# A change to a kernel

A Trainium2 kernel in raw Bass. Each change is traced through the code before it is run; then its result is given, and at the end why.

## The inputs

From the reference program:

~~~python
kernel_name = 'mk_conv_attn_hybrid_d2_conv_nhwc384_r4_f24f1f'
~~~

The reference program's inputs, by name, type and shape:

~~~text
x: float32 [32, 16, 16, 96]
L0_conv_w_qkv: float32 [96, 288]
L0_conv_b_qkv: float32 [288]
L0_conv_w_proj: float32 [96, 96]
L0_conv_b_proj: float32 [96]
L1_attn_qkv_w: float32 [96, 288]
L1_attn_qkv_b: float32 [288]
L1_attn_proj_w: float32 [96, 96]
L1_attn_proj_b: float32 [96]
L1_attn_lambda_k1: float32 [12, 8]
L1_attn_lambda_v1: float32 [12, 8]
L1_attn_lambda_k2: float32 [12, 8]
L1_attn_lambda_v2: float32 [12, 8]
L1_ffn_gate_w: float32 [96, 4]
L1_ffn_gate_b: float32 [4]
L1_ffn_w1: float32 [4, 96, 384]
L1_ffn_b1: float32 [4, 384]
L1_ffn_w2: float32 [4, 384, 96]
L1_ffn_b2: float32 [4, 96]
~~~

## The kernel

This version passes the check below. Parts that the changes do not touch are left out, as marked.

~~~python
from contextlib import ExitStack
import math
import numpy as np
import concourse.bass as bass
from concourse import mybir
F32 = mybir.dt.float32
F32R = mybir.dt.float32r
I32 = mybir.dt.int32
BF16 = mybir.dt.bfloat16
ALU = mybir.AluOpType
ACT = mybir.ActivationFunctionType
AX = mybir.AxisListType
B, HI, WI, C = 32, 16, 16, 96
WS = 8
NH, HD = 12, 8
T = WS * WS
TP = 2 * T
IM = 2
NB = B // IM
NI = HI * WI // TP
NP = IM * NI
N = IM * HI * WI
NIT = HI * WI
NW = N // T
# ... lines 25 to 31 stand in the diff
SCALE = HD ** -0.5
LAMBDA_INIT = 0.8 - 0.6 * math.exp(-0.3)
GN_EPS, LN_EPS = 1e-5, 1e-5
NE, HID = 4, 4 * C
CH = HID // 128
FT = 512
NFT = NB * N // FT
FP = FT // TP
NPA = NB * NP
# ... lines 41 to 46 stand in the diff
            return ctx.enter_context(nc.sbuf_tensor(name, shape, dt))
        def sem(name):
            return ctx.enter_context(nc.semaphore(name))
        ident = sb("ident", [128, 128])
        group_mean = sb("group_mean", [C, C])
        head_of = sb("head_of", [C, NH])
        head_rows = sb("head_rows", [NH, C])
# ... lines 54 to 60 left out
        minus_half = sb("minus_half", [128, NP])
        ln_eps = sb("ln_eps", [128, NP])
# ... lines 63 to 70 stand in the diff
        wproj1 = sb("wproj1", [C, C])
        bproj1 = sb("bproj1", [C + 1, C])
# ... lines 73 to 76 left out
        lam_in = sb("lam_in", [NH, 4, HD])
        lam_prod = sb("lam_prod", [NH, 2, HD])
        lam_sum = sb("lam_sum", [NH, 2])
        lam_exp = sb("lam_exp", [NH, 2])
        lam_dif = sb("lam_dif", [NH, 1])
        lam_keep = sb("lam_keep", [NH, 1])
# ... lines 83 to 87 left out
        h2T_all = sb("h2T_all", [C + 1, NB * N])
        scores = sb("scores", [128, NPA, NE])
        parts_room = sb("parts_room", [128, 2, PARTS * N // 2])
        parts = [parts_room[0:C, n, :].bitcast(BF16).rearrange("c (a n) -> c a n", a=PARTS) for n in range(2)]
        rest_room = sb("rest_room", [128, 2, N])
# ... lines 93 to 97 left out
        g_max, g_sum, g_rsum = [parts_room[:, 1, at:at + NPA] for at in range(2 * NPA * NE, 2 * NPA * NE + 3 * NPA, NPA)]
# ... lines 99 to 101 left out
        def sb1(name, shape, dt=F32):
            return phase1.enter_context(nc.sbuf_tensor(name, shape, dt))
        x_in = [sb1(f"x_in{u}", [128, NP, C]) for u in range(2)]
        x_res = [sb1(f"x_res{u}", [128, NP, C]) for u in range(2)]
        xT = sb1("xT", [C, N])
# ... lines 107 to 111 left out
        gn_spread = sb1("gn_spread", [C, IM])
        gn_var = sb1("gn_var", [C, IM])
# ... lines 114 to 121 stand in the diff
        probs = [sb1(f"probs{p}", [128, HP, TP]) for p in range(2)]
        o_sb = sb1("o_sb", [C, IM, 2 * NIT])
        o_rden = sb1("o_rden", [128, NI * NH])
        o_norm = sb1("o_norm", [128, NP * NH, HD])
        oT_sb = sb1("oT_sb", [C + 1, N])
# ... lines 127 to 132 left out
        h1T = [sb1(f"h1T{u}", [C + 1, N]) for u in range(2)]
# ... lines 134 to 144 left out
        h2T = sb1("h2T", [C + 1, N])
# ... lines 146 to 153 left out
        out_sb = [sb(f"out_sb{u}", [128, FP, C]) for u in range(2)]
        mix_dram = nc.dram_tensor("mix_dram", [NPA, NE, 128], F32, kind="Internal").ap()
        parts_dram = nc.dram_tensor("parts_dram", [2, 2, PARTS, C, N], BF16, kind="Internal").ap()
        ps = ctx.enter_context(nc.psum_tensor("ps", [128, 8, 512], F32))
        FRONT, TAIL_A, TAIL_B, OUT_B = 0, 1, 2, 7
        S_BANKS, P_BANKS = 3, 5
# ... lines 160 to 163 left out
        v_ps = ps[:, FRONT, 0:NW * HP * HD].rearrange("p (w a d) -> p w a d", w=NW, d=HD)
        s_ps = ps[:, S_BANKS:S_BANKS + 2, 0:HP * T].rearrange("p b (h s) -> p b h s", s=T)
        pT_ps = ps[:, P_BANKS:P_BANKS + 2, 0:3 * TP]
        max_ps = ps[KROWS:KROWS + MROWS, P_BANKS, 3 * TP:3 * TP + TP // 2].bitcast(BF16)
        o_ps = ps[0:C, OUT_B, :]
        oT1_ps = ps[:, TAIL_A, 0:NI * NH * 16].rearrange("p (h d) -> p h d", d=16)
# ... lines 170 to 172 left out
        kv_ps = [ps[:, bank, 0:NI * 2 * C].rearrange("p (q c) -> p q c", q=NI) for bank in (TAIL_A, TAIL_B)]
# ... lines 174 to 184 left out
        lam_loaded = sem("lam_loaded")
        weights_loaded = sem("weights_loaded")
        experts_loaded = sem("experts_loaded")
        x_loaded = [sem(f"x_loaded{u}") for u in range(2)]
        parts_stored = sem("parts_stored")
        packed_loaded = sem("packed_loaded")
        mix_stored = sem("mix_stored")
        mix_loaded = [sem(f"mix_loaded{u}") for u in range(2)]
        out_stored = [sem(f"out_stored{u}") for u in range(2)]
        pool_const = sem("pool_const")
        zeros_set = sem("zeros_set")
# ... lines 196 to 204 left out
        lam_col_copied = sem("lam_col_copied")
        wq1T_copied = sem("wq1T_copied")
# ... lines 207 to 213 stand in the diff
        gn_stat_step = sem("gn_stat_step")
        gn_stats_ready = sem("gn_stats_ready")
# ... lines 216 to 230 left out
        k_ready = sem("k_ready")
        k_part1 = sem("k_part1")
# ... lines 233 to 239 stand in the diff
        neg_max_ready = sem("neg_max_ready")
        max_part1 = sem("max_part1")
# ... lines 242 to 244 left out
        shifted_ready = sem("shifted_ready")
# ... lines 246 to 281 left out
        h2T_kept = sem("h2T_kept")
# ... lines 283 to 301 left out
        out_ready = sem("out_ready")
        blk = ctx.enter_context(nc.Block())
# ... lines 304 to 310 stand in the diff
            return k + (u + n) // 2, (u + n) % 2
        def flat_weights(n):
            pattern = ("p e n -> p (e n)", "p e c n -> p (e c n)")[n]
            parts_of = (up_parts, down_parts)[n]
            return [v.rearrange(pattern) for v in ((up_w, down_w)[n], parts_of[0][:], parts_of[1][:])]
        def schedule(eng, iteration, also=None):
            def one(b):
# ... lines 318 to 320 left out
            for b in range(2):
                one(b)
            with eng.Fori(1, NB // 2 - 1) as k:
                for u in range(2):
                    iteration(k, u, True, True, True, True, True)
            for b in range(NB - 2, NB + 1):
                one(b)
        @blk.sync
        def _(sp):
            def load(dst, src, s):
# ... lines 331 to 361 stand in the diff
            load_block(x_in[1], 0, 1, x_loaded[1])
            for n, a in enumerate((lk1, lv1, lk2, lv2)):
# ... lines 364 to 373 stand in the diff
            load(wqkv1[C:C + 1, :], b1a.rearrange("(a n) -> a n", a=1), weights_loaded)
            load(wproj1[:, :], wp1, weights_loaded)
            load(gate_w[0:C, :], gw, weights_loaded)
            load(gate_w[C:C + 1, :], gb.rearrange("(a n) -> a n", a=1), weights_loaded)
            sp.wait_ge(zeros_set, 3)
            load(bproj1[C:C + 1, :], bp1.rearrange("(a n) -> a n", a=1), weights_loaded)
            pack(0, 0)
            def fetch(k, u):
                met(sp)
                sp.wait_ge(x_kept, nth(k, u) - 2)
                sp.wait_ge(xT_ready, nth(k, u) - 2)
                load_block(x_in[u], k, u, x_loaded[u])
# ... lines 386 to 388 left out
            load(up_w[0:C, :, :], ew1.rearrange("e c n -> c e n"), experts_loaded)
            load(up_w[C:C + 1, :, :], eb1.rearrange("(a e) n -> a e n", a=1), experts_loaded)
            load(down_w[:, :, :, :].rearrange("p e c n -> p (e c) n"),
                 ew2.rearrange("e (c p) n -> p (e c) n", p=128), experts_loaded)
            sp.dma_start(down_b[:, :], eb2.rearrange("e n -> n e"), allow_slow_non_contiguous=True)\
                .then_inc(experts_loaded, 16)
            with sp.Fori(1, NB // 2 - 1) as k:
# ... lines 396 to 400 left out
            def store_mix(half):
                sp.wait_ge(mixT_copied, half + 1)
                sp.dma_start(mix_dram[half * NPA // 2:(half + 1) * NPA // 2, :, :].rearrange("t e n -> (t e) n"),
                             mixT[:, half, :]).then_inc(mix_stored, 16)
                sp.wait_ge(mix_stored, 16 * (half + 1))
            def load_mix(t, u):
                src = mix_dram[bass.ds(t * FP, FP), :, :].rearrange("(a t) e n -> a (t e n)", a=1)
                load(mix_rows[u][:, :, :, :].rearrange("p t e n -> p (t e n)"), src.broadcast_to([C, FP * NE * 128]),
# ... lines 409 to 421 stand in the diff
            for u in range(2):
                sp.wait_ge(scaled_step, 7 * (u + 1))
# ... lines 424 to 426 left out
            with sp.Fori(1, NFT // 2 - 1) as k:
                for u in range(2):
                    sp.wait_ge(scaled_step, 7 * nth(k, u))
                    load_mix(2 * k + u + 2, u)
                    store(k, u)
# ... lines 432 to 438 stand in the diff
            pool.memset(group_mean[:, :], 1.0 / GC).then_inc(pool_const, 1)
            pool.memset(head_of[:, :], 1.0).then_inc(pool_const, 1)
            pool.memset(head_rows[:, :], 1.0).then_inc(pool_const, 1)
            pool.memset(block[:, :], 1.0).then_inc(pool_const, 1)
            pool.memset(lower[:, :, :], 1.0).then_inc(pool_const, 1)
# ... lines 444 to 451 stand in the diff
            pool.affine_select(out=ident[:, :], in_=ident[:, :], compare_op=ALU.not_equal, fill=1.0, base=0,
                               pattern=[[-1, 128]], channel_multiplier=1).then_inc(pool_const, 1)
            groups = group_mean[:, :].rearrange("p (g c) -> p g c", c=GC)
            blocks = block[:, :].rearrange("p (h d) -> p h d", d=HD)
            keep(group_mean, groups, [[-GC, C // GC], [0, GC]], 0, 1, 0)
            keep(head_of, head_of[:, :], [[-HD, NH]], 0, 1, 0)
# ... lines 458 to 471 stand in the diff
            pool.memset(h1T[0][C:C + 1, :], 1.0).then_inc(consts_ready, 1)
            pool.memset(h1T[1][C:C + 1, :], 1.0).then_inc(consts_ready, 1)
            pool.memset(h2T[C:C + 1, :], 1.0).then_inc(consts_ready, 1)
            pool.memset(head_keys[:, :, :, :], 0.0).then_inc(kpad_step, 1)
# ... lines 476 to 482 stand in the diff
                pool.tensor_tensor(gn_rstd[:, :], gn_var[:, :], minus_half[0:C, 0:IM], ALU.pow)\
# ... lines 484 to 493 left out
            def input_parts(t, u):
                first, second = in_parts[u]
                pool.wait_ge(in_part1, t + 1)
                pool.tensor_tensor(second[:, :], h2T_all[:, bass.ds(t * FT, FT)], first[:, :].bitcast(F32),
                                   ALU.subtract).then_inc(in_part2, 1)
            def iteration(k, u, norm, project, attend, tail_a, tail_b):
                if project:
# ... lines 501 to 510 left out
                    ln_rstd(*after(k, u, -1), ln1_mv, ln1_var, ln1_rstd, ln1_mv_ready, ln1_var_ready, ln1_rstd_ready)
# ... lines 512 to 524 stand in the diff
            schedule(pool, iteration, lambda: (weight_second_part(0), weight_second_part(1)))
            iteration(NB // 2, 1, False, False, False, False, True)
            with pool.Fori(1, NFT // 2) as k:
                for u in range(2):
                    input_parts(2 * k + u, u)
# ... lines 530 to 536 stand in the diff
                last.then_inc(xT_ready, 1)
            def gmean(k, u):
# ... lines 539 to 549 left out
            def v_proj(k, u, half):
                pe.wait_ge(k_rest, nth(k, u))
                if half:
                    pe.wait_ge(v_copied, 2 * nth(k, u) - 1)
                wv = wqkv0[:, 2 * C:3 * C].rearrange("p (a b d) -> p a b d", b=2, d=HD)
                for w in range(half * NWI, (half + 1) * NWI):
                    for odd in range(2):
                        last = pe.matmul(v_ps[odd * T:(odd + 1) * T, w, :, :], xh[u][:, w * T:(w + 1) * T],
                                         wv[:, :, odd, :], start=True, stop=True)
                last.then_inc(v_ready, 1)
# ... lines 560 to 574 stand in the diff
                pe.wait_ge(max_part2, done + 1)
                pe.wait_ge(probs_ready, done)
                pe.transpose(max_ps, neg_max_parts[:, :], ident_b[:, :]).then_inc(max_ready, 1)
# ... lines 578 to 591 stand in the diff
                pe.wait_ge(probs_ready, done + 1)
                pe.wait_ge(v_copied, 2 * (2 * k + u) + p // NI + 1)
                if p % NI == 0:
                    pe.wait_ge(o_copied, IM * (2 * k + u) + p // NI)
                for w2 in range(2):
                    w = 2 * p + w2
                    at = (w % NWI) * T
                    for hp in range(HP):
                        g, r = hp % 3, hp // 3
                        last = pe.matmul(o_ps[g * VW:(g + 1) * VW, r * NIT + at:r * NIT + at + T],
                                         v_heads[u][:, w, hp, :], probs[p % 2][:, hp, w2 * T:(w2 + 1) * T],
                                         start=True, stop=True)
                last.then_inc(pv_done, 1)
            def oT1(k, u, im):
# ... lines 606 to 609 left out
                elif not (is_first(k) and u == 0):
                    pe.wait_ge(feat_ready, done - 1)
                for p in range(NI):
# ... lines 613 to 616 left out
            def oT2(k, u):
                pe.wait_ge(o_norm_ready, IM * nth(k, u))
                for p in range(NP):
                    last = pe.transpose(oT2_ps[:, p * TP:(p + 1) * TP],
                                        o_norm[:, p * NH:(p + 1) * NH, :].rearrange("p h d -> p (h d)"), ident[:, :])
# ... lines 622 to 633 left out
            def kv(k, u, im):
# ... lines 635 to 637 left out
                for p in range(NI):
                    at = (im * NI + p) * TP
                    last = pe.matmul(kv_ps[im][:, p, :], h1T[u][:, at:at + TP], wqkv1[:, C:3 * C],
                                     start=True, stop=True)
                last.then_inc(kv_ready, 1)
            def attn_sum(k, u):
                pe.wait_ge(feat_ready, IM * nth(k, u))
                for im in range(IM):
                    for p in range(NI):
                        f = feat[:, im * NI + p, :]
                        last = pe.matmul(attn_ps[:, im, :], f[:, C:2 * C], f[:, 0:C], start=p == 0, stop=p == NI - 1)
# ... lines 649 to 657 left out
            def y1(k, u):
                pe.wait_ge(fold_copied, nth(k, u))
                for p in range(NP):
                    last = pe.matmul(y1_ps[:, p, :], h1T[u][:, p * TP:(p + 1) * TP], fold_w[:, p // NI, :],
# ... lines 662 to 668 left out
            def gate(k, u):
                pe.wait_ge(h2T_copied, nth(k, u))
                for p in range(NP):
                    last = pe.matmul(gate_ps[:, p, :], h2T[:, p * TP:(p + 1) * TP], gate_w[:, :],
# ... lines 673 to 678 left out
            def up(t, u, n):
# ... lines 680 to 682 left out
                if is_first(t) and n == 0:
                    pe.wait_ge(weight_part2, 2)
                if n >= 4 or not is_first(t):
# ... lines 686 to 688 left out
            def iteration(k, u, norm, project, attend, tail_a, tail_b):
                n, j, a, b = after(k, u, 2), after(k, u, 1), after(k, u, -1), after(k, u, -2)
                def when(there, step, *args):
                    if there:
                        step(*args)
                when(attend, scores_of, k, u, 0)
                when(tail_b, kv, *b, 1)
                when(project, v_proj, *j, 0)
# ... lines 697 to 700 left out
                when(project, v_proj, *j, 1)
# ... lines 702 to 724 left out
                when(tail_a, h1_transpose, *a)
                when(tail_b, gate, *b)
# ... lines 727 to 733 stand in the diff
            pe.wait_ge(consts_ready, 6)
            pe.wait_ge(wqk0_ready, 1)
# ... lines 736 to 753 left out
            def down(t, n):
                e, c = n // CH, n % CH
                pe.wait_ge(hidden_part2, t * NE * CH + n + 1)
                if c == 0 and (e >= 2 or not is_first(t)):
# ... lines 758 to 761 left out
            def final(t, u):
                pe.wait_ge(scaled_step, 7 * (t + 1))
                if not is_first(t):
# ... lines 765 to 768 left out
            def mix_transpose(half):
                pe.wait_ge(g_mix_ready, half + 1)
                pe.transpose(mixT_ps, g_mix[:, half * 128:(half + 1) * 128], ident[:, :]).then_inc(mixT_ready, 1)
# ... lines 772 to 806 left out
            with pe.Fori(1, NFT // 2) as k:
                for u in range(2):
                    tile(2 * k + u, u, False)
            for n in range(NE * CH - LAG, NE * CH):
                down(NFT - 1, n)
            final(NFT - 1, 1)
        @blk.scalar
        def _(act):
# ... lines 815 to 829 left out
            def copy_v(k, u, half):
                act.wait_ge(v_ready, 2 * (2 * k + u) + half + 1)
                if not is_first(k):
                    act.wait_ge(pv_done, NP * (nth(k, u) - 2))
                ws = slice(half * NWI, (half + 1) * NWI)
                for odd in range(2):
                    last = act.activation(v_heads[u][odd * T:(odd + 1) * T, ws, :, odd * 16:odd * 16 + HD],
                                          v_ps[odd * T:(odd + 1) * T, ws, :, :], ACT.Copy)
                last.then_inc(v_copied, 1)
            def pack_max(k, u, p):
                act.wait_ge(max_ready, NP * (2 * k + u) + p + 1)
                act.activation(q_packed[u][KROWS:KROWS + MROWS, :, p * TP:(p + 1) * TP],
                               max_ps.unsqueeze(1).broadcast_to([MROWS, HP, TP]), ACT.Copy).then_inc(max_packed, 1)
            def exp_probs(k, u, p):
                done = NP * (2 * k + u) + p
                act.wait_ge(shifted_ready, done + 1)
                if not (is_first(k) and u == 0 and p < 2):
                    act.wait_ge(pv_done, done - 1)
                act.activation(probs[p % 2][:, :, :].rearrange("p (b h) t -> p b (h t)", b=2), pT_ps, ACT.Exp,
                               scale=SCALE).then_inc(probs_ready, 1)
            def copy_o(k, u, im):
                done = IM * (2 * k + u) + im
                act.wait_ge(pv_done, NI * (done + 1))
                if not (is_first(k) and u == 0):
# ... lines 854 to 859 left out
            def copy_h1T(k, u):
                act.wait_ge(h1T_ready, nth(k, u))
                if not is_first(k):
# ... lines 863 to 869 stand in the diff
            def exp_kv(k, u, im):
                done = IM * (2 * k + u) + im
                act.wait_ge(kv_neg_ready, done + 1)
                act.wait_ge(feat_ready, IM * (2 * k + u))
                pairs = slice(im * NI, (im + 1) * NI)
# ... lines 875 to 879 left out
            def copy_h2T(k, u):
                act.wait_ge(h2T_ready, nth(k, u))
                act.wait_ge(gate_ready, nth(k, u) - 1)
                act.wait_ge(h2T_kept, nth(k, u) - 1)
                act.activation(h2T[0:C, :], h2T_ps, ACT.Copy).then_inc(h2T_copied, 1)
# ... lines 885 to 891 stand in the diff
            def exp_gate(group):
                act.wait_ge(g_shift_ready, group + 1)
                pairs = GATE_GROUPS[group]
                act.activation(g_exp[:, pairs, :], g_shift[:, pairs, :], ACT.Exp).then_inc(g_exp_ready, 1)
            def iteration(k, u, norm, project, attend, tail_a, tail_b):
                n, j, a, b = after(k, u, 2), after(k, u, 1), after(k, u, -1), after(k, u, -2)
                drained = tail_a and not attend
                def when(there, step, *args):
                    if there:
                        step(*args)
                when(tail_a, exp_probs, *a, 3)
                when(tail_b, exp_kv, *b, 0)
                when(project, second_part, *j, 0)
                when(project, second_part, *j, 1)
                when(project, copy_v, *j, 0)
                when(tail_b, exp_kv, *b, 1)
                when(attend, pack_max, k, u, 0)
                when(project, copy_v, *j, 1)
# ... lines 910 to 921 left out
                when(project, keep_x, *j)
# ... lines 923 to 946 left out
            def tile(t, u):
                for n in range(NE * CH):
                    act.wait_ge(up_ready, t * NE * CH + n + 1)
                    if n >= 4 or not is_first(t):
# ... lines 951 to 953 left out
                    if is_first(t) and n == 1:
                        copy_aproj(*last_block)
                    if is_first(t) and n == 7:
# ... lines 957 to 959 left out
                    if n == 3 and not (isinstance(t, int) and (t == 0 or t == NFT - 1)):
# ... lines 961 to 965 left out
            act.wait_ge(h2T_kept, NB)
            tile(1, 1)
            with act.Fori(1, NFT // 2 - 1) as k:
                for u in range(2):
                    tile(2 * k + u, u)
            tile(NFT - 2, 0)
            tile(NFT - 1, 1)
        @blk.vector
        def _(dve):
# ... lines 975 to 984 left out
            def gn_spread_of(k, u):
# ... lines 986 to 990 left out
                dve.tensor_tensor(gn_sq[:, :], gn_dif[:, :], gn_dif[:, :], ALU.mult).then_inc(gn_sq_ready, 1)
# ... lines 992 to 996 left out
            def gn_apply(k, u):
                dve.wait_ge(gn_rstd_ready, nth(k, u))
                if not is_first(k):
                    dve.wait_ge(v_ready, 2 * (nth(k, u) - 2))
                for im in range(IM):
                    cols = slice(im * NIT, (im + 1) * NIT)
                    last = dve.tensor_scalar(xh[u][0:C, cols], xT[:, cols], gn_mean[:, im:im + 1],
                                             gn_rstd[:, im:im + 1], ALU.subtract, ALU.mult)
                last.then_inc(xh_ready, 1)
            def rest_of(k, u, s):
                dve.wait_ge((q_part1, k_part1)[s], nth(k, u))
# ... lines 1008 to 1022 stand in the diff
                dve.wait_ge(max_part2, done)
                dve.tensor_reduce(neg_max[:, :].rearrange("p (b h) -> p b h", b=2), s_ps, AX.X, ALU.max, negate=True)\
                    .then_inc(neg_max_ready, 1)
            def max_parts(k, u, p):
# ... lines 1027 to 1029 left out
                dve.tensor_copy(neg_max_parts[:, 0:NH], neg_max[:, :]).then_inc(max_part1, 1)
                dve.wait_ge(max_part1, done + 1)
                dve.tensor_tensor(neg_max_parts[:, NH:2 * NH], neg_max[:, :], neg_max_parts[:, 0:NH], ALU.subtract)\
                    .then_inc(max_part2, 1)
            def normalise(k, u, im):
                done = IM * (2 * k + u) + im
                dve.wait_ge(oT1_ready, done + 1)
                dve.reciprocal(o_rden[:, :], oT1_ps[:, :, HD]).then_inc(o_rden_ready, 1)
                dve.wait_ge(o_rden_ready, done + 1)
                dve.wait_ge(oT2_ready, nth(k, u) - 1)
                dve.tensor_tensor(o_norm[:, im * NI * NH:(im + 1) * NI * NH, :], oT1_ps[:, :, 0:HD],
                                  o_rden[:, :].unsqueeze(2).broadcast_to([128, NI * NH, HD]), ALU.mult)\
# ... lines 1042 to 1055 left out
            def norm1(k, u):
                dve.wait_ge(ln1_rstd_ready, nth(k, u))
                dve.wait_ge(h1T_ready, nth(k, u) - 1)
                for p in range(NP):
                    last = dve.tensor_scalar(h1[:, p, :], t1[u][:, p, :], ln1_mv[:, p, 0:1], ln1_rstd[:, p:p + 1],
                                             ALU.subtract, ALU.mult)
                last.then_inc(h1_ready, 1)
            def kv_negative(k, u, im):
# ... lines 1064 to 1066 left out
                dve.tensor_scalar(kv_neg[:, im * NI:(im + 1) * NI, :], kv_ps[im], 0.0, None, ALU.min)\
                    .then_inc(kv_neg_ready, 1)
            def features(k, u, im):
                pairs = slice(im * NI, (im + 1) * NI)
# ... lines 1071 to 1074 left out
            def mask_attn(k, u):
                dve.wait_ge(attn_ready, nth(k, u))
                dve.wait_ge(aproj_ready, nth(k, u) - 1)
                dve.tensor_tensor(attn_sb[:, :, :], attn_ps, attn_mask[:, :].unsqueeze(1).broadcast_to([C, IM, C]),
                                  ALU.mult).then_inc(attn_masked, 1)
            def copy_fold(k, u):
                dve.wait_ge(fold_ready, nth(k, u))
                dve.wait_ge(y1_ready, nth(k, u) - 1)
                dve.tensor_tensor(fold_w[:, :, :], fold_ps, bproj1[:, :].unsqueeze(1).broadcast_to([C + 1, IM, C]),
                                  ALU.add).then_inc(fold_copied, 1)
            def residual2(k, u):
                pair = (2 * k + u) * NP
                dve.wait_ge(y1_ready, nth(k, u))
                dve.tensor_tensor(t2_all[:, bass.ds(pair, NP), :], y1_ps, t1[u][:, :, :], ALU.add).then_inc(t2_ready, 1)
                met(dve)
                dve.wait_ge(t2_ready, nth(k, u))
                for p in range(NP):
                    last = dve.bn_stats(ln2_stats[:, p, :], t2_all[:, bass.ds(pair + p, 1), :].rearrange("p a c -> p (a c)"))
# ... lines 1093 to 1098 left out
            def norm2(k, u):
# ... lines 1100 to 1102 left out
                for p in range(NP):
                    last = dve.tensor_scalar(h2[:, p, :],
                                             t2_all[:, bass.ds(pair + p, 1), :].rearrange("p a c -> p (a c)"),
                                             ln2_mv[:, p, 0:1], ln2_rstd[:, p:p + 1], ALU.subtract, ALU.mult)
                last.then_inc(h2_ready, 1)
            def copy_gate(k, u):
                dve.wait_ge(gate_ready, nth(k, u))
                dve.tensor_copy(scores[:, bass.ds((2 * k + u) * NP, NP), :], gate_ps).then_inc(gate_copied, 1)
# ... lines 1111 to 1115 left out
            def over_experts(v):
                return v.unsqueeze(2).broadcast_to([*v.shape, NE])
# ... lines 1118 to 1123 left out
            def gate_softmax(group):
# ... lines 1125 to 1128 left out
                link(dve.tensor_tensor(g_prob[:, pairs, :], g_exp[:, pairs, :], over_experts(g_rsum[:, pairs]),
                                       ALU.mult))
            def gate_compare(group):
                pairs = GATE_GROUPS[group]
                prob = g_prob[:, pairs, :]
                others = prob.unsqueeze(2).broadcast_to([*prob.shape[:2], NE, NE])
                own = prob.unsqueeze(3).broadcast_to([*prob.shape[:2], NE, NE])
                link(dve.tensor_tensor(g_above[:, pairs, :, :], others, own, ALU.is_gt))
                link(dve.tensor_tensor(g_equal[:, pairs, :, :], others, own, ALU.is_equal))
            def gate_rank(group):
# ... lines 1139 to 1141 left out
                low = lower[:, :, :].rearrange("p a b -> p (a b)").unsqueeze(1).broadcast_to(list(ge.shape))
                link(dve.tensor_tensor(ge, ge, low, ALU.mult))
                link(dve.tensor_tensor(ga, ga, ge, ALU.add))
                link(dve.tensor_reduce(g_rank[:, pairs, :], g_above[:, pairs, :, :], AX.X, ALU.add))
            def gate_shares(group):
                pairs = GATE_GROUPS[group]
                mix = g_mix[:, :].rearrange("p (n e) -> p n e", e=NE)[:, pairs, :]
                link(dve.scalar_tensor_tensor(mix, g_rank[:, pairs, :], 1.5, g_prob[:, pairs, :], ALU.is_lt, ALU.mult))
# ... lines 1150 to 1152 left out
                dve.tensor_tensor(mix, mix, over_experts(g_rsum[:, pairs]), ALU.mult).then_inc(g_mix_ready, 1)
            def copy_mix(half):
                dve.wait_ge(mixT_ready, half + 1)
                dve.tensor_copy(mixT[:, half, :], mixT_ps).then_inc(mixT_copied, 1)
            def iteration(k, u, norm, project, attend, tail_a, tail_b):
                n, j, a, b = after(k, u, 2), after(k, u, 1), after(k, u, -1), after(k, u, -2)
                drained = tail_a and not attend
                def when(there, step, *args):
                    if there:
                        step(*args)
# ... lines 1163 to 1185 left out
                when(tail_b, norm2, *b)
                when(attend, max_parts, k, u, 3)
# ... lines 1188 to 1198 stand in the diff
            dve.wait_ge(setup_step, 2)
            for u in range(2):
# ... lines 1201 to 1212 stand in the diff
                                       wqkv0[:, s * C:(s + 1) * C].rearrange("p (a b d) -> p b d a", b=2, d=HD))
            last.then_inc(wqk0_ready, 1)
# ... lines 1215 to 1218 left out
            dve.tensor_tensor(offsets_sq[:, :], offsets_f[:, :], offsets_f[:, :], ALU.mult).then_inc(offs_sq_ready, 1)
            dve.wait_ge(lam_loaded, 16 * 4)
            dve.tensor_tensor(lam_prod[:, :, :], lam_in[:, 0:4:2, :], lam_in[:, 1:4:2, :], ALU.mult)\
# ... lines 1222 to 1237 left out
            dve.wait_ge(gauss_ready, 1)
            dve.scalar_tensor_tensor(attn_mask[:, :], gauss[:, :], lam_col[:, 0:1], block[:, :], ALU.mult, ALU.mult)\
# ... lines 1240 to 1246 stand in the diff
            def mix_expert(t, k, u, e):
                acc = y_acc[u][:, :].rearrange("p (t n) -> p t n", n=TP)
# ... lines 1249 to 1254 left out
                dve.scalar_tensor_tensor(acc if e == 0 else scaled,
                                         down_ps[e % 2].rearrange("p (t n) -> p t n", n=TP), down_b[:, e:e + 1],
                                         mix_rows[u][:, :, e, :], ALU.add, ALU.mult).then_inc(scaled_step, 1)
                if e:
                    dve.wait_ge(scaled_step, 7 * t + 2 * e)
                    dve.tensor_tensor(acc, acc, scaled, ALU.add).then_inc(scaled_step, 1)
                    dve.wait_ge(scaled_step, 7 * t + 2 * e + 1)
# ... lines 1262 to 1268 stand in the diff
                dve.wait_ge(hidden_part1, t * NE * CH + n + 1)
                dve.wait_ge(hidden_ready, t * NE * CH + n + 1)
                if n >= 4 or not is_first(t):
# ... lines 1272 to 1313 left out
            with dve.Fori(1, NFT // 2) as k:
                for u in range(2):
                    tile(2 * k + u, k, u, False)
            mix_expert(NFT - 1, NFT // 2 - 1, 1, NE - 1)
            finish_tile(NFT - 1, NFT // 2 - 1, 1)
# ... lines 1319 to 1335 left out
~~~

## The check

Each version is built for the chip and then run in the instruction-level simulator with its race detector on. The run must end, and the outputs must be finite and agree with the reference within bounds. A version can fail by a data race, a semaphore race, a deadlock, NaN or inf, wrong values, a read of memory that it has not written, or a refusal by the build. The simulator fills memory that was never written with NaN and refuses most reads of bytes that still belong to an earlier tile.

## Change 1, to the kernel above

~~~diff
--- before.py
+++ after.py
@@ -25,7 +25,8 @@
 NWI = NIT // T
 HP = NH // 2
 PARTS = 3
-SLOTS = 6
+PRODUCTS = ((0, 0), (0, 1), (0, 2), (1, 0), (1, 1), (2, 0))
+SLOTS = len(PRODUCTS)
 KROWS = 2 * SLOTS * HD
 MROWS = 2 * NH
 GC = C // 32
@@ -41,6 +42,7 @@
 LAG = 3
 GATE_GROUPS = (slice(0, NPA - 2 * NP), slice(NPA - 2 * NP, NPA))
 VW = 32
+X_LOADS = 4
 def build(nc, x, w0, b0, wp0, bp0, w1a, b1a, wp1, bp1, lk1, lv1, lk2, lv2, gw, gb, ew1, eb1, ew2, eb2, out):
     with ExitStack() as ctx:
         def sb(name, shape, dt=F32):
@@ -63,8 +65,7 @@
         wqkv0 = sb("wqkv0", [C + 1, 3 * C])
         wqk0 = sb("wqk0", [C + 1, 2, C])
         ident_b = sb("ident_b", [128, 128], BF16)
-        pair_rows = sb("pair_rows", [KROWS, 2])
-        head_keys = sb("head_keys", [MROWS, HP, 2, T], BF16)
+        head_keys = sb("head_keys", [MROWS, 2, HP, T], BF16)
         wproj0 = sb("wproj0", [C + 1, C])
         wqkv1 = sb("wqkv1", [C + 1, 3 * C])
         wq1T = sb("wq1T", [C, C + 1])
@@ -114,8 +115,7 @@
         gn_rstd = sb1("gn_rstd", [C, IM])
         xh = [sb1(f"xh{u}", [C + 1, N]) for u in range(2)]
         q_packed = [sb1(f"q_packed{u}", [KROWS + MROWS, HP, N], BF16) for u in range(2)]
-        k_packed = sb1("k_packed", [KROWS, HP, N], BF16)
-        k_split = [sb1(f"k_split{u}", [KROWS + MROWS, HP, NW, 2, T], BF16) for u in range(2)]
+        k_split = [sb1(f"k_split{u}", [KROWS + MROWS, 2, HP, NW, T], BF16) for u in range(2)]
         v_heads = [sb1(f"v_heads{u}", [128, NW, HP, VW]) for u in range(2)]
         neg_max = sb1("neg_max", [128, NH])
         neg_max_parts = sb1("neg_max_parts", [128, MROWS], BF16)
@@ -207,7 +207,6 @@
         wqk0_ready = sem("wqk0_ready")
         kpad_step = sem("kpad_step")
         kpad_loaded = sem("kpad_loaded")
-        h2T_ones = sem("h2T_ones")
         ident_ready = sem("ident_ready")
         xT_ready = sem("xT_ready")
         xT_copied = sem("xT_copied")
@@ -233,7 +232,7 @@
         k_rest = sem("k_rest")
         k_part2 = sem("k_part2")
         k_part3 = sem("k_part3")
-        k_split_ready = sem("k_split_ready")
+        k_cleared = sem("k_cleared")
         v_ready = sem("v_ready")
         v_copied = sem("v_copied")
         scores_ready = sem("scores_ready")
@@ -304,7 +303,7 @@
         def nth(k, u):
             return 2 * k + u + 1
         def met(eng):
-            eng.wait_ge(pool_const, 22)
+            eng.wait_ge(pool_const, 19)
         def is_first(t):
             return isinstance(t, int) and t == 0
         def after(k, u, n):
@@ -331,31 +330,29 @@
                 sp.dma_start(dst, src).then_inc(s, 16)
             def load_block(dst, k, u, s):
                 for im in range(IM):
-                    for wr in range(NI):
-                        for wc in range(2):
-                            src = x[bass.ds(IM * (2 * k + u) + im, 1), wr * WS:(wr + 1) * WS, wc * WS:(wc + 1) * WS, :]
-                            load(dst[wc * T:(wc + 1) * T, im * NI + wr, :], src.rearrange("b i j c -> (b i) j c"), s)
+                    for wc in range(NI):
+                        src = x[bass.ds(IM * (2 * k + u) + im, 1), :, wc * WS:(wc + 1) * WS, :]
+                        load(dst[:, im * NI + wc, :], src.rearrange("b i j c -> (b i) j c"), s)
             def pack(k, u):
                 n = nth(k, u)
                 for s, part3 in enumerate((q_part3, k_part3)):
                     if s == 1:
                         if not is_first(k):
                             sp.wait_ge(shifted_ready, NP * (n - 2))
-                        if not (is_first(k) and u == 0):
-                            sp.wait_ge(k_split_ready, n - 1)
+                        else:
+                            sp.wait_ge(k_cleared, u + 1)
                     sp.wait_ge(part3, n)
                     sp.dma_start(parts_dram[u, s, :, :, :].rearrange("a c n -> c a n"), parts[s][:, :, :])\
                         .then_inc(parts_stored, 16)
                 sp.wait_ge(parts_stored, 32 * n)
-                half = SLOTS * HD
-                for s, dst in enumerate((q_packed[u], k_packed)):
-                    for part, slot, count in ((0, 0, 3), (1, 3, 2), (2, 5, 1)):
-                        for odd in range(2):
-                            src = parts_dram[u, s, :, odd * C // 2:(odd + 1) * C // 2, :]\
-                                .rearrange("a (d h) n -> a d (h n)", d=HD)
-                            src = src[part:part + 1].broadcast_to([count, HD, HP * N]) if s == 0 else src[0:count]
-                            at = odd * half + slot * HD
-                            load(dst[at:at + count * HD, :, :].rearrange("p h n -> p (h n)"), src, packed_loaded)
+                q_src, k_src = [parts_dram[u, s, :, :, :].rearrange("a (e h) n -> a e (h n)", h=HP) for s in range(2)]
+                for slot, (q_part, k_part) in enumerate(PRODUCTS):
+                    at = slot * 2 * HD
+                    load(q_packed[u][at:at + 2 * HD, :, :].rearrange("p h n -> p (h n)"), q_src[q_part], packed_loaded)
+                    for odd in range(2):
+                        own = slice(at + odd * HD, at + (odd + 1) * HD)
+                        load(k_split[u][own, odd, :, :, :].rearrange("p h w s -> p (h w s)"),
+                             k_src[k_part, odd * HD:(odd + 1) * HD, :], packed_loaded)
             load_block(x_in[0], 0, 0, x_loaded[0])
             load(wqkv0[0:C, :], w0, wqkv0_loaded)
             load(wqkv0[C:C + 1, :], b0.rearrange("(a n) -> a n", a=1), wqkv0_loaded)
@@ -364,10 +361,9 @@
                 load(lam_in[:, n, :], a, lam_loaded)
             sp.wait_ge(kpad_step, 3)
             for u in range(2):
-                for hp in range(HP):
-                    one = head_keys[:, hp, :, :].rearrange("p b s -> p (b s)").unsqueeze(1)
-                    load(k_split[u][KROWS:KROWS + MROWS, hp, :, :, :].rearrange("p w b s -> p w (b s)"),
-                         one.broadcast_to([MROWS, NW, 2 * T]), kpad_loaded)
+                for w in range(NW):
+                    load(k_split[u][KROWS:KROWS + MROWS, :, :, w, :].rearrange("p b h s -> p (b h) s"),
+                         head_keys[:, :, :, :].rearrange("p b h s -> p (b h) s"), kpad_loaded)
             load(wproj0[0:C, :], wp0, weights_loaded)
             load(wproj0[C:C + 1, :], bp0.rearrange("(a n) -> a n", a=1), weights_loaded)
             load(wqkv1[0:C, :], w1a, weights_loaded)
@@ -409,13 +405,11 @@
                      mix_loaded[u])
             def store(k, u):
                 sp.wait_ge(out_ready, nth(k, u))
-                for im in range(2):
-                    for wc in range(2):
-                        for wr in range(2):
-                            dst = out[bass.ds(2 * (2 * k + u) + im, 1), wr * WS:(wr + 1) * WS,
-                                      wc * WS:(wc + 1) * WS, :]
-                            sp.dma_start(dst.rearrange("b i j c -> (b i) j c"),
-                                         out_sb[u][wc * T:(wc + 1) * T, im * NI + wr, :]).then_inc(out_stored[u], 16)
+                for im in range(IM):
+                    for wc in range(NI):
+                        dst = out[bass.ds(IM * (2 * k + u) + im, 1), :, wc * WS:(wc + 1) * WS, :]
+                        sp.dma_start(dst.rearrange("b i j c -> (b i) j c"), out_sb[u][:, im * NI + wc, :])\
+                            .then_inc(out_stored[u], 16)
             store_mix(0)
             load_mix(0, 0)
             load_mix(1, 1)
@@ -432,7 +426,7 @@
             for u in range(2):
                 store(NFT // 2 - 1, u)
             for u in range(2):
-                sp.wait_ge(out_stored[u], 16 * 8 * (NFT // 2))
+                sp.wait_ge(out_stored[u], 16 * X_LOADS * (NFT // 2))
         @blk.gpsimd
         def _(pool):
             pool.memset(ident[:, :], 0.0).then_inc(pool_const, 1)
@@ -444,8 +438,7 @@
             pool.iota(offsets[:, :], pattern=[[-1, C]], base=0, channel_multiplier=1).then_inc(pool_const, 1)
             pool.memset(minus_half[:, :], -0.5).then_inc(pool_const, 1)
             pool.memset(ln_eps[:, :], LN_EPS).then_inc(pool_const, 1)
-            pool.memset(pair_rows[:, :], 1.0).then_inc(pool_const, 1)
-            pool.wait_ge(pool_const, 10)
+            pool.wait_ge(pool_const, 9)
             def keep(t, view, pattern, base, mult, n):
                 pool.affine_select(out=view, in_=view, compare_op=ALU.is_ge, fill=0.0, base=base,
                                    pattern=pattern, channel_multiplier=mult).then_inc(pool_const, 1)
@@ -458,14 +451,12 @@
             keep(head_rows, head_rows[:, :], [[1, C]], 0, -HD, 0)
             keep(block, blocks, [[-HD, NH], [0, HD]], 0, 1, 0)
             keep(lower, lower[:, :, :], [[1, NE], [-1, NE]], -1, 0, 0)
-            keep(pair_rows, pair_rows[:, 0:1], [[0, 1]], KROWS // 2 - 1, -1, 0)
-            keep(pair_rows, pair_rows[:, 1:2], [[0, 1]], -KROWS // 2, 1, 0)
-            pool.wait_ge(pool_const, 18)
+            pool.wait_ge(pool_const, 15)
             keep(group_mean, groups, [[GC, C // GC], [0, GC]], GC - 1, -1, 0)
             keep(head_of, head_of[:, :], [[HD, NH]], HD - 1, -1, 0)
             keep(head_rows, head_rows[:, :], [[-1, C]], HD - 1, HD, 0)
             keep(block, blocks, [[HD, NH], [0, HD]], HD - 1, -1, 0)
-            pool.wait_ge(pool_const, 22)
+            pool.wait_ge(pool_const, 19)
             pool.memset(xh[0][C:C + 1, :], 1.0).then_inc(consts_ready, 1)
             pool.memset(xh[1][C:C + 1, :], 1.0).then_inc(consts_ready, 1)
             pool.memset(oT_sb[C:C + 1, :], 1.0).then_inc(consts_ready, 1)
@@ -476,7 +467,7 @@
             for part in range(2):
                 pool.wait_ge(kpad_step, part + 1)
                 pool.affine_select(out=head_keys[:, :, :, :], in_=head_keys[:, :, :, :], compare_op=ALU.not_equal,
-                                   fill=1.0, base=-part * NH, pattern=[[-2, HP], [-1, 2], [0, T]],
+                                   fill=1.0, base=-part * NH, pattern=[[-1, 2], [-2, HP], [0, T]],
                                    channel_multiplier=1).then_inc(kpad_step, 1)
             def gn_rstd_of(k, u):
                 pool.wait_ge(gn_var_ready, nth(k, u))
@@ -512,13 +503,12 @@
                 if tail_b:
                     kb, ub = after(k, u, -2)
                     pool.wait_ge(h2T_copied, nth(kb, ub))
-                    pool.tensor_copy(h2T_all[0:C, bass.ds((2 * kb + ub) * N, N)], h2T[0:C, :]).then_inc(h2T_kept, 1)
+                    pool.tensor_copy(h2T_all[:, bass.ds((2 * kb + ub) * N, N)], h2T[:, :]).then_inc(h2T_kept, 1)
             def weight_second_part(n):
                 w, first, second = flat_weights(n)
                 pool.wait_ge(weight_part1, n + 1)
                 pool.tensor_tensor(second, w, first.bitcast(F32), ALU.subtract).then_inc(weight_part2, 1)
             gn_rstd_of(0, 0)
-            pool.memset(h2T_all[C:C + 1, :], 1.0).then_inc(h2T_ones, 1)
             third_part(0, 0, 0)
             third_part(0, 0, 1)
             gn_rstd_of(0, 1)
@@ -530,7 +520,7 @@
         @blk.tensor
         def _(pe):
             def x_transpose(k, u):
-                pe.wait_ge(x_loaded[u], 16 * 2 * NP * (k + 1))
+                pe.wait_ge(x_loaded[u], 16 * X_LOADS * (k + 1))
                 pe.wait_ge(v_copied, 2 * (nth(k, u) - 1))
                 for p in range(NP):
                     last = pe.transpose(xT_ps[:, p * TP:(p + 1) * TP], x_in[u][:, p, :], ident[:, :])
@@ -560,15 +550,14 @@
             def scores_of(k, u, p):
                 done = NP * (2 * k + u) + p
                 if p == 0:
-                    pe.wait_ge(k_split_ready, nth(k, u))
-                    pe.wait_ge(packed_loaded, 16 * 12 * nth(k, u))
+                    pe.wait_ge(packed_loaded, 16 * 3 * SLOTS * nth(k, u))
                 pe.wait_ge(neg_max_ready, done)
-                for w2 in range(2):
-                    w = 2 * p + w2
-                    for hp in range(HP):
+                for hp in range(HP):
+                    for w2 in range(2):
+                        w = 2 * p + w2
                         last = pe.matmul(s_ps[w2 * T:(w2 + 1) * T, hp // 3, 2 * (hp % 3):2 * (hp % 3) + 2, :],
                                          q_packed[u][0:KROWS, hp, w * T:(w + 1) * T],
-                                         k_split[u][0:KROWS, hp, w, :, :], start=True, stop=True)
+                                         k_split[u][0:KROWS, :, hp, w, :], start=True, stop=True)
                 last.then_inc(scores_ready, 1)
             def max_transpose(k, u, p):
                 done = NP * (2 * k + u) + p
@@ -578,14 +567,15 @@
             def shifted_scores(k, u, p):
                 pe.wait_ge(max_packed, NP * (2 * k + u) + p + 1)
                 if is_first(k) and u == 0 and p == 0:
-                    pe.wait_ge(kpad_loaded, 16 * 2 * HP)
+                    pe.wait_ge(kpad_loaded, 16 * 2 * NW)
                 for hp in range(HP):
                     for w2 in range(2):
                         w = 2 * p + w2
                         at = (hp % 3) * TP + w2 * T
-                        last = pe.matmul(pT_ps[:, hp // 3, at:at + T],
-                                         k_split[u][:, hp, w, :, :].rearrange("p b s -> p (b s)"),
-                                         q_packed[u][:, hp, w * T:(w + 1) * T], start=True, stop=True)
+                        for odd in range(2):
+                            last = pe.matmul(pT_ps[odd * T:(odd + 1) * T, hp // 3, at:at + T],
+                                             k_split[u][:, odd, hp, w, :],
+                                             q_packed[u][:, hp, w * T:(w + 1) * T], start=True, stop=True)
                 last.then_inc(shifted_ready, 1)
             def pv(k, u, p):
                 done = NP * (2 * k + u) + p
@@ -727,7 +717,7 @@
                 when(norm, k_proj, *n)
                 when(attend, shifted_scores, k, u, 3)
                 when(tail_a, kv, *a, 0)
-            pe.wait_ge(pool_const, 22)
+            pe.wait_ge(pool_const, 19)
             x_transpose(0, 0)
             gmean(0, 0)
             gvar(0, 0)
@@ -863,7 +853,7 @@
                     act.wait_ge(y1_ready, nth(k, u) - 2)
                 act.activation(h1T[u][0:C, :], h1T_ps, ACT.Copy).then_inc(h1T_copied, 1)
             def keep_x(k, u):
-                act.wait_ge(x_loaded[u], 16 * 2 * NP * (k + 1))
+                act.wait_ge(x_loaded[u], 16 * X_LOADS * (k + 1))
                 if not is_first(k):
                     act.wait_ge(t1_ready, nth(k, u) - 2)
                 act.activation(x_res[u][:, :, :], x_in[u][:, :, :], ACT.Copy).then_inc(x_kept, 1)
@@ -885,7 +875,6 @@
             def input_part(t, u):
                 if is_first(t):
                     act.wait_ge(h2T_kept, 2)
-                    act.wait_ge(h2T_ones, 1)
                 if not (isinstance(t, int) and t < 2):
                     act.wait_ge(up_ready, (t - 1) * NE * CH)
                 act.activation(in_parts[u][0][:, :], h2T_all[:, bass.ds(t * FT, FT)], ACT.Copy).then_inc(in_part1, 1)
@@ -1008,15 +997,6 @@
                 dve.wait_ge((q_part3, k_part3)[s], nth(k, u) - 1)
                 dve.tensor_tensor(rest[s][:, :], qk_ps, parts[s][:, 0, :], ALU.subtract)\
                     .then_inc((q_rest, k_rest)[s], 1)
-            def split_keys(k, u):
-                dve.wait_ge(packed_loaded, 16 * 12 * nth(k, u))
-                if not is_first(k):
-                    dve.wait_ge(shifted_ready, NP * (nth(k, u) - 2))
-                src = k_packed[:, :, :].rearrange("p h (w s) -> p (h w) s", s=T)
-                dst = k_split[u][0:KROWS, :, :, :, :].rearrange("p h w b s -> p (h w) b s")
-                for odd in range(2):
-                    last = dve.tensor_scalar(dst[:, :, odd, :], src, pair_rows[:, odd:odd + 1], None, ALU.mult)
-                last.then_inc(k_split_ready, 1)
             def maxima(k, u, p):
                 done = NP * (2 * k + u) + p
                 dve.wait_ge(scores_ready, done + 1)
@@ -1188,11 +1168,13 @@
                 when(tail_a, norm1, *a)
                 when(drained, gate_rank, 0)
                 when(norm, rest_of, *n, 0)
-                when(project, split_keys, *j)
                 when(tail_b, copy_gate, *b)
                 when(drained, gate_shares, 0)
                 when(norm, rest_of, *n, 1)
                 when(tail_a, kv_negative, *a, 0)
+            def clear_keys(u):
+                dve.memset(k_split[u][0:KROWS, :, :, :, :].rearrange("p b h w s -> p (b h w s)").bitcast(F32), 0.0)\
+                    .then_inc(k_cleared, 1)
             for u in range(2):
                 dve.memset(v_heads[u][:, :, :, :], 0.0).then_inc(setup_step, 1)
             dve.memset(bproj1[:, :], 0.0).then_inc(zeros_set, 1)
@@ -1201,12 +1183,14 @@
                 for odd in range(2):
                     last = dve.memset(v_heads[u][odd * T:(odd + 1) * T, :, :, odd * 16 + HD:odd * 16 + HD + 1], 1.0)
                 last.then_inc(zeros_set, 1)
-            dve.wait_ge(pool_const, 22)
+            clear_keys(0)
+            dve.wait_ge(pool_const, 19)
             gn_stats_of(0, 0)
             gn_spread_of(0, 0)
             gn_var_of(0, 0)
             dve.wait_ge(consts_ready, 6)
             gn_apply(0, 0)
+            clear_keys(1)
             dve.wait_ge(wqkv0_loaded, 32)
             for s in range(2):
                 last = dve.tensor_copy(wqk0[:, s, :].rearrange("p (b d a) -> p b d a", b=2, d=HD),
@@ -1240,7 +1224,6 @@
                 .then_inc(setup_step, 1)
             dve.wait_ge(setup_step, 6)
             rest_of(0, 1, 0)
-            split_keys(0, 0)
             rest_of(0, 1, 1)
             schedule(dve, iteration)
             dve.wait_ge(experts_loaded, 16 * 4)
@@ -1262,7 +1245,7 @@
             def finish_tile(t, k, u):
                 dve.wait_ge(final_ready, t + 1)
                 if not isinstance(t, int) or t >= 2:
-                    dve.wait_ge(out_stored[u], 16 * 8 * k)
+                    dve.wait_ge(out_stored[u], 16 * X_LOADS * k)
                 dve.tensor_tensor(out_sb[u][:, :, :], final_ps, t2_all[:, bass.ds(t * FP, FP), :], ALU.add)\
                     .then_inc(out_ready, 1)
             def hidden_rest(t, n):
~~~

### Trace

1. The diff in order.
 - Constants: PRODUCTS gives SLOTS = 6; X_LOADS = 4.
 - `pair_rows` and `k_packed` go; `head_keys` becomes [24, 2, 6, 64]; `k_split` becomes [120, 2, 6, 8, 64].
 - Semaphores: `h2T_ones` and `k_split_ready` go, `k_cleared` comes.
 - `pool_const` totals fall from 22 to 19.
 - SP: `load_block`, `pack`, kpad loads and `store` are reshaped.
 - Pool: two selects are dropped, the `head_keys` pattern changes, and `h2T_all` is copied with its ones row.
 - PE: new `packed_loaded` total, loop order, and pT matmuls split by `odd`.
 - ACT: `x_loaded` and `h2T_ones` waits change.
 - DVE: `split_keys` is removed, `clear_keys` is added, and the `out_stored` total changes.

2. `pool_const`. Six memsets through `lower`, the iota, `minus_half` and `ln_eps` make 9. The `ident` select makes 10 and five `keep` calls make 15. Four more make 19. The waits at 9, 15 and 19 match.

3. x and out. NI = 256/128 = 2 and IM = 2, so a block takes 4 loads of [128, 96]. Source `x[b, :, wc*8:wc*8+8, :]` gives 16·8 = 128 rows, so partition i*8+j holds window wr = i//8 in rows wr*64 onward. Each half of 64 rows is still one whole window, and `store` uses the same map. The token order inside an image changes consistently for load and store, with `attn_sum` summing over the image's pairs. Totals 16·4·(k+1) and 16·4·k match 4 transfers. This closes.

4. kpad. For each u, eight loads fill `k_split[u][96:120, :, :, w, :]`; b steps 6·8·64 and h steps 8·64, so (b h) merges. Two u by NW = 8 gives 16 loads, and PE waits `16 * 2 * NW`. The select value is channel − part·12 − b − 2hp, matching head 2hp+b. This closes.

5. Does the packing keep each head's values? `wqk0` orders channels (b d a), so `(e h) n` with h = 6 makes e = odd·8 + d, 16 rows. Slot `at = slot*16` puts q rows for both parities, and k rows only in their own `odd` plane. The other plane's rows must be zero. `clear_keys(u)` zeroes partitions 0 to 95, viewed as 3072 fp32, legal for a DVE memset. `pack(0,u)` waits `k_cleared >= u + 1` before any load into `k_split`. Later packs write only their own plane, so the zeros survive. Products (0,0),(0,1),(0,2),(1,0),(1,1),(2,0) match the old slots. The values are right.

6. PE operands. `pT_ps[odd*T:(odd+1)*T]` starts at partition 0 or 64 with M = 64, a legal column tile position. Every score and pT matmul is `start=True, stop=True`, so no partial sum can be cleared. `s_ps` is written by the same matmuls in another loop order, with one increment on the last. This closes.

7. Is the Pool read of the ones row `h2T[96]` ordered after the Pool memset? That memset raises `consts_ready`; PE waits 6, and the copy waits `h2T_copied`, which ACT raises only after PE results. The chain closes it, and dropping `h2T_ones` follows.

8. Reuse of `k_split[u]` and `q_packed[u]`. Pack n waits `shifted_ready >= 4(n-2)`, after which all scores and shifted matmuls of the block with the same u are done. The q store of pack n into `parts_dram[u, 0]` precedes that wait; it needs `q_part3` of n, whose projection PE issues in iteration n−2, after `scores_of(n-2, 0)` waited for the loads of n−2. Data reuse closes.

9. What did the removed `k_split_ready` wait carry? Formerly pack n did `sp.wait_ge(k_split_ready, n - 1)`, and `split_keys` for n−1 had waited `packed_loaded` in full. So the loads of n were issued only after all loads of n−1 had landed and been waited on. Now the pair is gone, yet `packed_loaded` is still one semaphore for all blocks.

10. First trips. Pack 1 issues 18 loads, total 288. PE waits `16 * 3 * SLOTS * 1 = 288`. Pack 2 issues 18 more. Is pack 2 held until the 288 has been waited for? Its printed waits are `part3 >= 2`, `k_cleared >= 2` and `parts_stored >= 64`. `parts_stored` counts only the DRAM stores. `k_cleared` comes from DVE setup. `part3` of block 2 follows `second_part(*j)`, which ACT issues in iteration 0 ahead of `pack_max(0,0,0)`; the rest for block 2 is made in DVE setup by `rest_of(0, 1, ...)`. None follows `scores_of(0,0,0)`.

11. Could the queue order the two packs? The Trainium skill's DMA page says completion is not FIFO per issuing engine, and warns that two in-flight DMAs sharing one semaphore can let an early total be filled by the later one. Thus increments from pack 2 may satisfy the wait at 288 while a load of pack 1 is outstanding.

12. A middle trip, n = 9: pack 9 waits `shifted_ready >= 28`, so block 7 is finished, which says nothing of block 8's loads. ACT reaches `second_part` of 9 after `exp_probs` of block 7, pair 3, and before `pack_max` of block 8. The last trip, n = 32, needs shifted 120, block 30; the wait for block 31, 8928, is again unprotected by the printed lines. SP's `fetch` could add an order through `x_kept`, since `keep_x` stands after `pack_max`; the lines placing `fetch` against `pack` are left out. The last two packs have no further x block to fetch, so a fetch between them has no purpose.

13. Remaining semaphores. `x_loaded[u]` is guarded by `x_kept` and `xT_ready` of n−2; `out_stored[u]` by the wait in `finish_tile`; `parts_stored` by SP's own wait. Only `packed_loaded` lost its guard.

14. Weighing: values, shapes, counts and buffer reuse hold. The one fault is the shared `packed_loaded`, where a wait for block n can be met by increments for block n+1. It is met at the second pack by the printed waits, with the unseen fetch placement as the reservation. A semaphore race is forecast.

Verdict before the run: it fails with a semaphore race (chance of passing: 27 in 100).

### Result

The version failed with a semaphore race.

~~~text
SemaphoreRace: SP (I-129) increments semaphore 107:packed_loaded from 288 to 304 and is not ordered after PE (I-733)'s wait for it >= 288, which can be met by SP (I-99) (incremented it to 32), SP (I-100) (incremented it to 48), SP (I-101) (incremented it to 64), SP (I-102) (incremented it to 80), SP (I-103) (incremented it to 96), SP (I-104) (incremented it to 112), SP (I-105) (incremented it to 128), SP (I-106) (incremented it to 144), SP (I-107) (incremented it to 160), SP (I-108) (incremented it to 176), SP (I-109) (incremented it to 192), SP (I-110) (incremented it to 208), SP (I-111) (incremented it to 224), SP (I-112) (incremented it to 240), SP (I-113) (incremented it to 256), SP (I-114) (incremented it to 272), SP (I-115) (incremented it to 288) and also by SP (I-100) (incremented it to 48), SP (I-101) (incremented it to 64), SP (I-102) (incremented it to 80), SP (I-103) (increme
~~~

## Trying a fix

Step 10 found it. SP I-129 is pack 2's first counted load, raising packed_loaded from 288 to 304; PE I-733 is block 1's wait in scores_of; I-99 to I-115 are counted pack 1 loads. The printed list is cut. Each parity needs its own count.

~~~diff
--- before.py
+++ after.py
@@ -188,5 +188,5 @@
         x_loaded = [sem(f"x_loaded{u}") for u in range(2)]
         parts_stored = sem("parts_stored")
-        packed_loaded = sem("packed_loaded")
+        packed_loaded = [sem(f"packed_loaded{u}") for u in range(2)]
         mix_stored = sem("mix_stored")
         mix_loaded = [sem(f"mix_loaded{u}") for u in range(2)]
@@ -349,9 +349,10 @@
                 for slot, (q_part, k_part) in enumerate(PRODUCTS):
                     at = slot * 2 * HD
-                    load(q_packed[u][at:at + 2 * HD, :, :].rearrange("p h n -> p (h n)"), q_src[q_part], packed_loaded)
+                    load(q_packed[u][at:at + 2 * HD, :, :].rearrange("p h n -> p (h n)"), q_src[q_part],
+                         packed_loaded[u])
                     for odd in range(2):
                         own = slice(at + odd * HD, at + (odd + 1) * HD)
                         load(k_split[u][own, odd, :, :, :].rearrange("p h w s -> p (h w s)"),
-                             k_src[k_part, odd * HD:(odd + 1) * HD, :], packed_loaded)
+                             k_src[k_part, odd * HD:(odd + 1) * HD, :], packed_loaded[u])
             load_block(x_in[0], 0, 0, x_loaded[0])
             load(wqkv0[0:C, :], w0, wqkv0_loaded)
@@ -551,5 +552,5 @@
                 done = NP * (2 * k + u) + p
                 if p == 0:
-                    pe.wait_ge(packed_loaded, 16 * 3 * SLOTS * nth(k, u))
+                    pe.wait_ge(packed_loaded[u], 16 * 3 * SLOTS * (k + 1))
                 pe.wait_ge(neg_max_ready, done)
                 for hp in range(HP):
~~~

Pack n now shares its semaphore only with pack n-2, and its loads follow `shifted_ready >= NP * (n - 2)`, which PE raises after its wait for that earlier pack. Each pack adds 288, so `16 * 3 * SLOTS * (k + 1)` matches. The semaphore total returns to the original. The risk is a left-out use of the old name, or a data race that leaned on the removed DVE waits; both seem less likely than a pass. Chance of passing: 82 in 100.

The patched version passed the check.

The passing run confirms that `packed_loaded[u]` with totals of 288 per pack removes the race, and the check found no second fault behind it; the patched version was not run on a chip. It cures the fault and keeps the whole change at the price of one more semaphore; consecutive packs may still overlap. "Each parity needs its own count" is too strong: a wait ordering the next loads behind PE's wait, or behind the landing of all the loads that it counts, would also do. "Only with pack n-2" should read every earlier pack of that parity.

## Why change 1 failed

A DMA increment that a wait for at least a count of DMA increments did not count races when it is ordered neither after that wait nor after the increments that the wait counted. The DMA page of the Trainium skill gives the reason: a later DMA's early completions can fill a shared count.

Before the change, `split_keys` waited for all of a block's loads before raising `k_split_ready`, and SP waited on that before the next pack's loads. On a chip, PE could read `q_packed` or `k_split` rows that have not landed (not run on a chip).

The trace in hindsight. The trace's forecast was right, by the true cause. Steps 9 to 11 decided it.

Step 12 is false in "The last trip, n = 32, needs shifted 120, block 30" and "block 31, 8928": NB = 32/2 = 16, so the last pack is n = 16, needing 4·14 = 56 (block 14), and block 15's wait was 288·15 = 4320. Its fetch argument rested on left-out lines. The result settles step 14's reservation for the second pack; later trips are not shown by the message. In the patched version, step 8's `shifted_ready` wait orders reuse of the semaphore as well as of the buffers.

To carry over. When a change deletes a processing step between DMA loads and their consumer, check whether that step's semaphore also ordered the next batch's increments of a shared completion semaphore after the increments that the consumer's wait counts, or after that wait itself; if that wait does not count the next batch's increments, one of the two orders must remain, or the two batches must count on different semaphores, as in the patched version.
